# A change to a kernel

A Trainium2 kernel in Tile for eight cores. Each change is traced through the code before it is run; then its result is given, and at the end why.

## The inputs

From the reference program:

~~~python
kernel_name = 'mk_decoder_preln_d1_seqx_r2_029c3d'
~~~

The reference program's inputs, by name, type and shape, before any split over the cores:

~~~text
x: bfloat16 [4, 1024, 512]
ctx_1024: bfloat16 [4, 1024, 512]
L0_attn_Wqkv: bfloat16 [512, 1536]
L0_attn_bqkv: bfloat16 [1536]
L0_attn_Wout: bfloat16 [512, 512]
L0_attn_bout: bfloat16 [512]
L0_xattn_wq: bfloat16 [512, 512]
L0_xattn_bq: bfloat16 [512]
L0_xattn_wk: bfloat16 [512, 512]
L0_xattn_bk: bfloat16 [512]
L0_xattn_wv: bfloat16 [512, 512]
L0_xattn_bv: bfloat16 [512]
L0_xattn_wo: bfloat16 [512, 512]
L0_xattn_bo: bfloat16 [512]
L0_xattn_pos_bias: bfloat16 [1024, 1024]
L0_xattn_gamma: bfloat16 [512]
L0_xattn_beta: bfloat16 [512]
L0_xattn_w1: bfloat16 [512, 2048]
L0_xattn_b1: bfloat16 [2048]
L0_xattn_w2: bfloat16 [2048, 512]
L0_xattn_b2: bfloat16 [512]
L0_ffn_w1: bfloat16 [2048, 512]
L0_ffn_conv_w: bfloat16 [2048, 1, 3]
L0_ffn_conv_b: bfloat16 [2048]
L0_ffn_w2: bfloat16 [512, 2048]
~~~

## The kernel

This version passes the check below.

~~~python
import math
import numpy as np
import concourse.tile as tile
from concourse import mybir, bass
from concourse.masks import make_identity
from concourse.libnrt import PhysicalAddress, get_dma_mask_from_physical, logical_to_physical_core_id
AF = mybir.ActivationFunctionType
ALU = mybir.AluOpType
AX = mybir.AxisListType
BF = mybir.dt.bfloat16
F16 = mybir.dt.float16
F32 = mybir.dt.float32
E = mybir.EngineType
G8 = [list(range(8))]
NH = 16
HALF = 512
EPS = 1e-5
B8 = ("core_a", "core_b", "hbm")
def input_shard_spec():
    return {
        "x": (("core_a", "core_b"), "hbm", None),
        "ctx_1024": (("core_a", "core_b"), "hbm", None),
        "L0_xattn_pos_bias": ("hbm", None),
        "L0_ffn_w1": (B8, None),
        "L0_ffn_w2": (None, B8),
    }
def _slopes():
    start = 2 ** (-2 ** (-(math.log2(NH) - 3)))
    return np.asarray([start**i for i in range(NH)], np.float32)
def _alibi_table():
    d = np.abs(np.arange(1024) - 511).astype(np.float32)
    return np.exp(-_slopes()[:, None] * d[None, :])
def _core_table():
    t = np.zeros((2, 128, 2 + 32 + 128), np.float32)
    sl = _slopes()
    tok = np.arange(128)[:, None] + 128 * np.arange(4)[None, :]
    for hf in range(2):
        t[hf, :, 0] = 1.0 if hf == 1 else 0.0
        t[hf, :, 1] = 1.0 if hf == 0 else 0.0
        for a in range(4):
            for b in range(4):
                t[hf, :, 2 + a * 8 + b] = 1.0 if abs(a - b) >= 2 else 0.0
                ga, gb = 4 * hf + a, 4 * (1 - hf) + b
                t[hf, :, 2 + a * 8 + 4 + b] = 1.0 if abs(ga - gb) >= 2 else 0.0
        up, dn = 511.5 - tok, tok + 0.5
        dq, dk = (up, dn) if hf == 0 else (dn, up)
        t[hf, :, 34:98] = np.exp(-dq[:, :, None] * sl).reshape(128, 64)
        t[hf, :, 98:162] = np.exp(-dk[:, :, None] * sl).reshape(128, 64)
    return t
def weave(chains, skew):
    n = max(len(c) for c in chains) + skew * (len(chains) - 1)
    for t in range(n):
        for a, c in enumerate(chains):
            i = t - skew * a
            if 0 <= i < len(c) and c[i] is not None:
                c[i]()
def kernel(tc, ins, outs):
    with tc.manual_schedule(engines={E.PE, E.Activation, E.DVE, E.Pool}):
        _body(tc, ins, outs)
def _body(tc, ins, outs):
    import ml_dtypes
    from contextlib import ExitStack
    nc = tc.nc
    pe, dve, act, pool, sp = nc.tensor, nc.vector, nc.scalar, nc.gpsimd, nc.sync
    alib_d = nc.inline_tensor(_alibi_table().astype(ml_dtypes.bfloat16), name="alibi_tab")
    core_d = nc.inline_tensor(_core_table(), name="core_tab")
    hf_sp = sp.partition_id() % 2
    def mm(out, lhsT, rhs, start, stop, **kw):
        pe.matmul(out, lhsT=lhsT, rhs=rhs, start=start, stop=stop, skip_group_check=True, **kw)
    def p2p(cc, out, in_, sem, arm, rank):
        lg = arm.logical
        ph = logical_to_physical_core_id(lg - lg % 8 + rank, arm.node_id_4)
        tgt = PhysicalAddress.from_phys(ph, node_id=arm.node_id_4)
        cc.remote_dma(out, in_, remote_sem=sem, pid=tgt.pnc, routing_id=tgt.rid,
                      dma_engine_mask=get_dma_mask_from_physical(int(arm) % 128, ph))
    with ExitStack() as top:
        cp = top.enter_context(tc.sbuf_pool(name="const", bufs=1))
        rp0 = top.enter_context(tc.sbuf_pool(name="rp0", bufs=1, side="right"))
        midst = ExitStack()
        mp = midst.enter_context(tc.sbuf_pool(name="mid", bufs=1, side="right"))
        st_s = ExitStack()
        stp = st_s.enter_context(tc.sbuf_pool(name="start", bufs=1, side="right"))
        pa = ExitStack()
        ap_ = pa.enter_context(tc.sbuf_pool(name="attn", bufs=1))
        psA = pa.enter_context(tc.psum_pool(name="psA", bufs=1))
        ident = cp.tile([128, 128], BF, name="ident")
        make_identity(nc, ident[:])
        nhalf = cp.tile([128, 1], F32, name="nhalf")
        pool.memset(nhalf[:], -0.5)
        warm = cp.tile([128, 512], BF, name="warm")
        dve.memset(warm[:].bitcast(F32), 0.0)
        wps = psA.tile([128, 512], F32, name="wps", tag="acc0", bufs=1)
        for i in range(14):
            mm(wps[:], warm[:, 0:128], warm[:], True, True)
        x_t = mp.tile([128, 4, 512], BF, name="x_t")
        xv = ins["x"][0].rearrange("(g p) d -> p g d", p=128)
        for g in range(4):
            sp.dma_start(out=x_t[:, g, :], in_=xv[:, g, :])
        wqkv = stp.tile([128, 4, 1536], BF, name="wqkv")
        wqkv_v = ins["L0_attn_Wqkv"].rearrange("(c p) n -> p c n", p=128)
        for j in (1, 0, 2):
            sp.dma_start(out=wqkv[:, :, 512 * j:512 * j + 512], in_=wqkv_v[:, :, 512 * j:512 * j + 512])
        vrow = cp.tile([60, 128], BF, name="vrow")
        o = 0
        for nm, n in (("L0_attn_bqkv", 12), ("L0_xattn_bq", 4), ("L0_xattn_bv", 4), ("L0_xattn_gamma", 4), ("L0_xattn_beta", 4), ("L0_xattn_b1", 16), ("L0_ffn_conv_b", 16)):
            act.dma_start(out=vrow[o:o + n, :], in_=ins[nm].rearrange("(j p) -> j p", p=128))
            o += n
        crow = cp.tile([16, 128, 3], BF, name="crow")
        act.dma_start(out=crow[:], in_=ins["L0_ffn_conv_w"].rearrange("(j p) o t -> j p (o t)", p=128))
        w1n = mp.tile([128, 2, 512], BF, name="w1n")
        sp.dma_start(out=w1n[:], in_=ins["L0_ffn_w1"].rearrange("(a p) d -> p a d", p=128))
        w2n = mp.tile([128, 4, 256], BF, name="w2n")
        sp.dma_start(out=w2n[:], in_=ins["L0_ffn_w2"].rearrange("(a p) d -> p a d", p=128))
        al = []
        def load_al(hp):
            t = ap_.tile([128, 2, 896], BF, name="al", bufs=4)
            src = bass.AP(alib_d[:].tensor, 1024 * 2 * hp, [[1, 128], [1024, 2], [1, 896]])
            sp.dma_start(out=t[:], in_=src)
            al.append(t)
        for hp in range(2):
            load_al(hp)
        ctab = cp.tile([128, 162], F32, name="ctab")
        sp.dma_start(out=ctab[:].rearrange("p (o k) -> p o k", o=1), in_=core_d[:].rearrange("h p k -> p h k")[:, bass.ds(hf_sp, 1), :])
        for hp in range(2, 4):
            load_al(hp)
        wout = mp.tile([128, 4, 512], BF, name="wout")
        sp.dma_start(out=wout[:], in_=ins["L0_attn_Wout"].rearrange("(c p) n -> p c n", p=128))
        pw = mp.tile([128, 4, 3, 128], BF, name="pw")
        pbv = ins["L0_xattn_pos_bias"]
        sp.dma_start(out=pw[:, 0, 0, :], in_=pbv[0:128, 384:512])
        sp.dma_start(out=pw[:, 3, 2, :], in_=pbv[384:512, 512:640])
        for a in range(4):
            lo, hi = max(a - 1, 0), min(a + 1, 3)
            sp.dma_start(out=pw[:, a, lo - a + 1:hi - a + 2, :],
                         in_=pbv[128 * a:128 * a + 128, bass.ds(hf_sp * 512 + 128 * lo, 128 * (hi - lo + 1))])
        xw = {}
        for nm in ("wk", "wq", "wv"):
            xw[nm] = mp.tile([128, 4, 512], BF, name="x_" + nm)
            sp.dma_start(out=xw[nm][:], in_=ins["L0_xattn_" + nm].rearrange("(c p) n -> p c n", p=128))
        ctxt = mp.tile([128, 4, 512], BF, name="ctxt")
        sp.dma_start(out=ctxt[:], in_=ins["ctx_1024"][0].rearrange("(g p) d -> p g d", p=128))
        rows = cp.tile([1, 4, 512], BF, name="rows")
        for k, nm in enumerate(("L0_attn_bout", "L0_xattn_bo", "L0_xattn_b2", "L0_xattn_bv")):
            sp.dma_start(out=rows[:, k, :], in_=ins[nm].rearrange("(o n) -> o n", o=1))
        gb_b = cp.tile([128, 2, 512], BF, name="gb_b")
        for k, nm in enumerate(("gamma", "beta")):
            sp.dma_start(out=gb_b[:, k, :], in_=ins["L0_xattn_" + nm].rearrange("(o n) -> o n", o=1).broadcast_to([128, 512]))
        ones_row = cp.tile([1, 128], BF, name="ones_row")
        dve.memset(ones_row[:], 1.0)
        onesf = cp.tile([128, 128], F32, name="onesf")
        dve.memset(onesf[:], 1.0)
        vpo = ap_.tile([128, 4, NH, 33], BF, name="vpo")
        dve.memset(vpo[:, :, :, 32:33], 1.0)
        vpr = ap_.tile([128, 4, NH, 33], BF, name="vpr")
        vps = ap_.tile([128, 4, NH, 33], BF, name="vps")
        ident32 = cp.tile([128, 128], F32, name="ident32")
        pool.tensor_copy(ident32[:], ident[:])
        mk = mp.tile([128, 3, 128], BF, name="mk")
        pool.memset(mk[:], 1.0)
        pool.affine_select(out=mk[:, 0, :], in_=mk[:, 0, :], pattern=[[1, 128]], compare_op=ALU.is_gt, fill=0.0, base=0, channel_multiplier=-1)
        pool.affine_select(out=mk[:, 2, :], in_=mk[:, 2, :], pattern=[[-1, 128]], compare_op=ALU.is_gt, fill=0.0, base=0, channel_multiplier=1)
        def ln_small(src, tag, nb=True):
            d = {}
            def s1():
                d["st"] = cp.tile([128, 6], F32, name="st", bufs=4)
                dve.bn_stats(d["st"][:], src())
            def s2():
                d["mv"] = cp.tile([128, 2], F32, name="mv", bufs=4)
                dve.bn_aggr(d["mv"][:], d["st"][:])
            def s3():
                d["ve"] = cp.tile([128, 1], F32, name="ve", bufs=4)
                dve.tensor_scalar(d["ve"][:], d["mv"][:, 1:2], EPS, None, ALU.add)
                d["rs"] = cp.tile([128, 1], F32, name="rs", bufs=4)
                pool.tensor_tensor(d["rs"][:], d["ve"][:], nhalf[:], ALU.pow)
            def s4():
                if nb:
                    d["nb"] = cp.tile([128, 1], F32, name="nb", bufs=4)
                    dve.scalar_tensor_tensor(d["nb"][:], d["mv"][:, 0:1], -1.0, d["rs"][:], ALU.mult, ALU.mult)
            return d, [s1, s2, s3, s4]
        xnT = stp.tile([128, 4, 512], BF, name="xnT")
        kTo = ap_.tile([128, 4, 512], BF, name="kTo")
        kTr = ap_.tile([128, 4, 512], BF, name="kTr")
        qT = ap_.tile([128, 4, 512], BF, name="qT")
        def ln1_chain(g):
            d, ch = ln_small(lambda: x_t[:, g, :], "a", nb=False)
            def norm():
                d["xn"] = stp.tile([128, 512], BF, name="xn", bufs=2)
                dve.tensor_scalar(d["xn"][:], x_t[:, g, :], d["mv"][:, 0:1], d["rs"][:], ALU.subtract, ALU.mult)
            def tp():
                pt = d["pt"] = psA.tile([128, 4, 128], BF, name="pt", tag="mm", bufs=2)
                for c in range(4):
                    pe.transpose(pt[:, c, :], d["xn"][:, 128 * c:128 * c + 128], ident[:])
            def ev():
                act.copy(xnT[:, :, 128 * g:128 * g + 128], d["pt"][:])
            return ch[:3] + [None, norm, tp, ev]
        weave([ln1_chain(g) for g in range(4)], 2)
        vcol = cp.tile([128, 60], F32, name="vcol")
        pt = psA.tile([128, 60], BF, name="ptv", tag="mm", bufs=2)
        pe.transpose(pt[:], vrow[:], ident[0:60, 0:60])
        dve.tensor_copy(vcol[:], pt[:])
        bqk, bqx, gam_c, bet_c, b1_c = vcol[:, 0:12], vcol[:, 12:16], vcol[:, 20:24], vcol[:, 24:28], vcol[:, 28:44]
        convb_c = vcol[:, 44:60]
        bvb = cp.tile([128, 4], BF, name="bvb")
        dve.tensor_copy(bvb[:], vcol[:, 8:12])
        def proj(kind, j):
            d = {}
            def a(c0):
                def f():
                    if c0 == 0:
                        d["ps"] = psA.tile([128, 512], F32, name="ps", tag="mm", bufs=2)
                    for c in (c0, c0 + 1):
                        if kind == "v":
                            mm(d["ps"][:], xnT[:, c, 128 * j:128 * j + 128], wqkv[:, c, 1024:1536], c == 0, c == 3)
                        else:
                            o = 512 if kind == "k" else 0
                            mm(d["ps"][:], wqkv[:, c, o + 128 * j:o + 128 * j + 128], xnT[:, c, :], c == 0, c == 3)
                return f
            def e():
                if kind == "v":
                    dve.tensor_copy(vpo[:, j, :, 0:32], d["ps"][:].rearrange("p (h d) -> p h d", h=NH))
                else:
                    o, dst = (4, kTo) if kind == "k" else (0, qT)
                    if kind == "q" and j == 0:
                        act.activation(dst[:, j, :], d["ps"][:], AF.Identity, bias=bqk[:, o + j:o + j + 1])
                    else:
                        dve.tensor_scalar(dst[:, j, :], d["ps"][:], bqk[:, o + j:o + j + 1], None, ALU.add)
            return [a(0), a(2), e]
        for f in proj("k", 0) + proj("q", 0):
            f()
        wsum = cp.tile([128, 2], F32, name="wsum")
        junk = stp.tile([128, 1024], BF, name="junk")
        act.activation(junk[:], w1n[:].rearrange("p a b -> p (a b)"), AF.Abs, accum_out=wsum[:, 0:1])
        act.activation(junk[:], w2n[:].rearrange("p a b -> p (a b)"), AF.Abs, accum_out=wsum[:, 1:2])
        wsg = cp.tile([128, 8, 2], F32, name="wsg")
        with tc.collective(replica_groups=G8, shared_outs=[wsg[:]], sems=1, stream="s0") as cc:
            inc = cc.remote_dma_broadcast_einops(wsg[:], wsum[:], remote_sem=cc.sems[0], repeat="R p f -> S p R f")
            cc.wait_inc(cc.sems[0], inc, acquire=[wsg[:]])
        from collections import defaultdict
        sched = defaultdict(list)
        def at(step, *fs):
            sched[step] += fs
        for g in range(4):
            at(g, *proj("v", g))
        for i, (kd, j) in enumerate((("k", 1), ("q", 1), ("k", 2), ("k", 3), ("q", 2), ("q", 3))):
            fs = proj(kd, j)
            st0 = (4, 6, 8, 10, 12, 24)[i]
            at(st0, fs[0])
            at(st0 + 1, fs[1], fs[2])
        def xch(part):
            def f():
                js = slice(2 * part, 2 * part + 2)
                outs_ = [kTr[:, js, :]] + ([vpr[:]] if part == 0 else [])
                with tc.collective(replica_groups=G8, shared_outs=outs_, sems=2, stream="kv%d" % part) as cc:
                    for arm in tc.SwitchCoreId([E.Pool]):
                        r = arm.logical % 8
                        p2p(cc, kTr[:, js, :], kTo[:, js, :], cc.sems[0], arm, r ^ 1)
                        if part == 0:
                            p2p(cc, vpr[:], vpo[:], cc.sems[1], arm, r ^ 1)
                    cc.wait_inc(cc.sems[0], 16, acquire=[kTr[:, js, :]])
                    if part == 0:
                        cc.wait_inc(cc.sems[1], 16, acquire=[vpr[:]])
            return f
        at(6, xch(0))
        at(12, xch(1))
        wmean = cp.tile([128, 2], F32, name="wmean")
        winv = cp.tile([128, 2], F32, name="winv")
        w1s = mp.tile([128, 4, 256], BF, name="w1s")
        w2s = mp.tile([128, 2, 512], BF, name="w2s")
        w1q = rp0.tile([128, 4, 8, 256], BF, name="w1q")
        w2q = cp.tile([128, 8, 2, 512], BF, name="w2q")
        wst = cp.tile([128, 2], F32, name="wst")
        wd = {}
        def wq0():
            dve.tensor_reduce(wst[:], wsg[:].rearrange("p r f -> p f r"), AX.X, ALU.add)
        def wq1():
            psw = psA.tile([128, 2], F32, name="psw", tag="mm", bufs=2)
            mm(psw[:], onesf[:], wst[:], True, True)
            dve.tensor_scalar(wmean[:], psw[:], 1.0 / (2048 * 512), 1e-5, ALU.mult, ALU.max)
            dve.reciprocal(winv[:], wmean[:])
        def wq2(k, part):
            def f():
                src = (w1n, w2n)[k][:].rearrange("p a b -> p (a b)")
                if part == 0:
                    wd[k] = mp.tile([128, 1024], F16, name="qt1", bufs=1)
                    dve.tensor_scalar(wd[k][:], src, winv[:, k:k + 1], 1536.0, ALU.mult, ALU.add)
                else:
                    dve.tensor_scalar(src, wd[k][:], 1536.0, -1.0, ALU.subtract, ALU.max)
                    dve.tensor_scalar(src, src, 1.0, None, ALU.min)
            return f
        def wtr(k):
            d = {}
            def a(i):
                def f():
                    if i == 0:
                        d["pt"] = psA.tile([128, 8, 128], BF, name="ptw", tag="mm", bufs=2)
                    for n in range(4 * i, 4 * i + 4):
                        src = w1n[:, n % 2, 128 * (n // 2):128 * (n // 2) + 128] if k == 0 else w2n[:, n % 4, 128 * (n // 4):128 * (n // 4) + 128]
                        pe.transpose(d["pt"][:, n, :], src, ident[:])
                return f
            def e():
                dst = w1s if k == 0 else w2s
                dve.tensor_copy(dst[:].rearrange("p a b -> p (a b)"), d["pt"][:].rearrange("p a b -> p (a b)"))
            return [a(0), a(1), e]
        def wbc():
            with tc.collective(replica_groups=G8, shared_outs=[w1q[:], w2q[:]], sems=1, stream="s1") as cc:
                i1 = cc.remote_dma_broadcast_einops(w1q[:], w1s[:], remote_sem=cc.sems[0], repeat="R p a f -> S p a R f")
                i2 = cc.remote_dma_broadcast_einops(w2q[:], w2s[:], remote_sem=cc.sems[0], repeat="R p a f -> S p R a f")
                cc.wait_inc(cc.sems[0], i1 + i2, acquire=[w1q[:], w2q[:]])
        gk = ctab[:, 98:162].rearrange("p (a h) -> p a h", a=4)
        fq = ctab[:, 34:98].rearrange("p (a h) -> p a h", a=4)
        def vsc(g):
            def f():
                dve.tensor_tensor(vps[:, g, :, :], vpr[:, g, :, :], gk[:, g, :].unsqueeze(2).broadcast_to([128, NH, 33]), ALU.mult)
            return f
        ewT = cp.tile([128, 6, 3, 128], BF, name="ewT")
        cf8 = cp.tile([8, 512], BF, name="cf8")
        wmx = cp.tile([128, 4], F32, name="wmx")
        cc_t = cp.tile([128, 4], F32, name="cc_t")
        c8 = cp.tile([128, 4, 8], BF, name="c8")
        def ew1():
            for a in range(4):
                pool.tensor_tensor(pw[:, a, :, :], pw[:, a, :, :], mk[:], ALU.mult)
            pool.tensor_scalar(pw[:, 0, 0, :], pw[:, 0, 0, :], ctab[:, 0:1], None, ALU.mult)
            pool.tensor_scalar(pw[:, 3, 2, :], pw[:, 3, 2, :], ctab[:, 1:2], None, ALU.mult)
        def ew2_(a):
            def f():
                dve.tensor_reduce(wmx[:, a:a + 1], pw[:, a, :, :].rearrange("p n j -> p (n j)"), AX.X, ALU.max)
            return f
        def ew2b():
            dve.tensor_scalar(wmx[:], wmx[:], 0.0, -1.0, ALU.max, ALU.mult)
            act.activation(cc_t[:], wmx[:], AF.Exp)
        ew2 = [ew2_(0), ew2_(1), ew2_(2), ew2_(3), ew2b]
        def ew3(a):
            def f():
                act.activation(pw[:, a, :, :], pw[:, a, :, :], AF.Exp, bias=wmx[:, a:a + 1])
                if a == 0:
                    pool.tensor_scalar(pw[:, 0, 0, :], pw[:, 0, 0, :], ctab[:, 0:1], None, ALU.mult)
                if a == 3:
                    pool.tensor_scalar(pw[:, 3, 2, :], pw[:, 3, 2, :], ctab[:, 1:2], None, ALU.mult)
            return f
        def ew4(a):
            d = {}
            def f():
                d["pt"] = psA.tile([128, 3, 128], BF, name="pt3", tag="mm", bufs=2)
                for n in range(3):
                    pe.transpose(d["pt"][:, n, :], pw[:, a, n, :], ident[:])
            def e():
                v = ewT[:, a, 2, :]
                dst = bass.AP(v.tensor, v.offset, [v.ap[0], [256, 3], [1, 128]])
                dve.tensor_copy(dst, d["pt"][:])
            return [f, e]
        def ew5a():
            dve.tensor_tensor(c8[:], ctab[:, 2:34].rearrange("p (a b) -> p a b", a=4), cc_t[:].unsqueeze(2).broadcast_to([128, 4, 8]), ALU.mult)
        def ew5b():
            pt = psA.tile([8, 4, 128], BF, name="pt4", tag="mm", bufs=2)
            for a in range(4):
                pe.transpose(pt[:, a, :], c8[:, a, :], ident[:])
            dve.tensor_copy(cf8[:], pt[:].rearrange("p a t -> p (a t)"))
        ew5 = [ew5a, ew5b]
        rout = cp.tile([1, 512], BF, name="rout")
        convwf = cp.tile([128, 3, 16], F32, name="convwf")
        def misc1a():
            ps = wd["r"] = psA.tile([1, 512], F32, name="psr", tag="mm", bufs=2)
            for c in range(3):
                mm(ps[:], bvb[:, c:c + 1], wout[:, c, :], c == 0, False)
        def misc1b():
            ps = wd["r"]
            mm(ps[:], bvb[:, 3:4], wout[:, 3, :], False, False)
            mm(ps[:], ones_row[:, 0:1], rows[:, 0, :], False, True)
            dve.tensor_copy(rout[:], ps[:])
        misc1 = [misc1a, misc1b]
        dcv = cp.tile([128, 16, 3, 128], BF, name="dcv")
        def dcvf(i):
            def f():
                dve.tensor_scalar(dcv[:, i // 3, i % 3, :], ident[:], convwf[:, i % 3, i // 3:i // 3 + 1], None, ALU.mult)
            return f
        def misc2():
            pt = psA.tile([128, 3, 16], BF, name="ptc", tag="mm", bufs=2)
            for t in range(3):
                pe.transpose(pt[:, t, :], crow[:, :, t], ident[0:16, 0:16])
            dve.tensor_copy(convwf[:], pt[:])
        def al_rev(hp, g):
            v = al[hp][:, :, 128 * g:128 * g + 512]
            (p0, p1), (h0, h1), _ = v.ap
            return bass.AP(v.tensor, v.offset + 511, [[p0, p1], [h0, h1], [-1, 512]])
        ao = mp.tile([128, 4, 512], BF, name="ao")
        aoT = mp.tile([128, 4, 512], BF, name="aoT")
        isq = 1.0 / math.sqrt(32.0)
        at(0, ew1)
        at(9, wq0)
        at(11, wq1)
        for i in range(4):
            at(14 + i, vsc(i))
        for i, (k, p_) in enumerate(((0, 0), (0, 1), (1, 0), (1, 1))):
            at(18 + i, wq2(k, p_))
        for k in range(2):
            fs = wtr(k)
            for i in range(3):
                at(24 + 3 * k + i, fs[i])
        at(30, wbc)
        for i in range(5):
            at(22 + i, ew2[i])
        for a in range(4):
            at(29 + 2 * a, ew3(a))
            fs = ew4(a)
            at(34 + 2 * a, fs[0])
            at(35 + 2 * a, fs[1])
        at(36, ew5[0])
        at(43, ew5[1])
        at(44, misc1[0])
        at(45, misc1[1])
        at(47, misc2)
        for i in range(48):
            at(49 + i // 4, dcvf(i))
        units = [(0, 0), (1, 0), (2, 0), (3, 0), (0, 1), (4, 0), (1, 1), (5, 0), (2, 1), (6, 0), (3, 1), (7, 0), (4, 1), (5, 1), (6, 1), (7, 1)]
        steps = [(hp, sd, g) for hp, sd in units for g in range(4)]
        accs, oss, pms = {}, {}, {}
        def aot(c):
            d = {}
            def f():
                d["pt"] = psA.tile([128, 4, 128], BF, name="pta", tag="mm", bufs=2)
                for a in range(4):
                    pe.transpose(d["pt"][:, a, :], ao[:, a, 128 * c:128 * c + 128], ident[:])
            def e():
                dve.tensor_copy(aoT[:, c, :], d["pt"][:].rearrange("p a t -> p (a t)"))
            return [f, e]
        def pv(i):
            hp, sd, g = steps[i]
            if g == 0:
                accs[hp, sd] = psA.tile([128, 4, 2, 33], F32, name="acc%d" % sd, bufs=1)
            acc, v = accs[hp, sd], (vpo, vps)[sd]
            for a in range(4):
                for r in range(2):
                    mm(acc[:, a, r, :], pms[i][:, r, 128 * a:128 * a + 128], v[:, g, 2 * hp + r, :], g == 0 and a == 0 and r == 0, g == 3)
            if g == 3:
                if sd == 0:
                    oss[hp] = ap_.tile([128, 4, 2, 33], F32, name="oS", bufs=5)
                    dve.tensor_copy(oss[hp][:], acc[:])
                else:
                    os_ = oss[hp]
                    tmp = ap_.tile([128, 4, 2, 33], F32, name="tmp", bufs=2)
                    dve.tensor_tensor(tmp[:], acc[:], fq[:, :, 2 * hp:2 * hp + 2].unsqueeze(3).broadcast_to([128, 4, 2, 33]), ALU.mult)
                    dve.tensor_tensor(os_[:], os_[:], tmp[:], ALU.add)
                    rc = ap_.tile([128, 4, 2], F32, name="rc", bufs=2)
                    dve.reciprocal(rc[:], os_[:, :, :, 32])
                    dve.tensor_tensor(ao[:, :, 64 * hp:64 * hp + 64].rearrange("p a (r d) -> p a r d", r=2), os_[:, :, :, 0:32],
                                      rc[:].unsqueeze(3).broadcast_to([128, 4, 2, 32]), ALU.mult)
                    if hp % 2 == 1:
                        fs = aot(hp // 2)
                        st0 = min(i + 8, 62) if hp < 7 else 99
                        at(st0, fs[0])
                        at(st0 + 1, fs[1])
        LAG = 3
        for i, (hp, sd, g) in enumerate(steps):
            j, r0 = hp // 2, 2 * (hp % 2)
            kk = (kTo, kTr)[sd]
            sc = psA.tile([128, 2, 512], F32, name="sc", bufs=2)
            for r in range(2):
                rr = 32 * (r0 + r)
                mm(sc[:, r, :], kk[rr:rr + 32, j, 128 * g:128 * g + 128], qT[rr:rr + 32, j, :], True, True, tile_position=(rr, 0))
            pr = ap_.tile([128, 2, 512], BF, name="pr", bufs=5)
            act.activation(pr[:], sc[:], AF.Exp, scale=isq)
            for f in sched.pop(i, ()):
                f()
            if sd == 0:
                pm = ap_.tile([128, 2, 512], BF, name="pm", bufs=4)
                dve.tensor_tensor(pm[:], pr[:], al_rev(hp, g), ALU.mult)
                pms[i] = pm
                if g == 3 and hp + 4 < 8:
                    load_al(hp + 4)
            else:
                pms[i] = pr
            if i == 10:
                st_s.close()
            if i >= LAG:
                pv(i - LAG)
        for i in range(len(steps) - LAG, len(steps)):
            pv(i)
        sched.clear()
        pa.close()
        late = top.enter_context(tc.sbuf_pool(name="late", bufs=1, reuse_waits="tile"))
        psB = top.enter_context(tc.psum_pool(name="psB", bufs=1, reuse_waits="tile"))
        def bank(shape=(128, 512), dt=F32):
            return psB.tile(list(shape), dt, name="mmb", tag="mm", bufs=8)
        wst_ = ExitStack()
        wp = wst_.enter_context(tc.sbuf_pool(name="wp", bufs=1, reuse_waits="tile"))
        af_s = ExitStack()
        bp = af_s.enter_context(tc.sbuf_pool(name="aft", bufs=1, reuse_waits="tile"))
        x1 = late.tile([128, 4, 512], F32, name="x1")
        x2 = late.tile([128, 4, 512], F32, name="x2")
        xqT = late.tile([128, 4, 512], BF, name="xqT")
        w1 = wp.tile([128, 4, 2048], BF, name="w1")
        sp.dma_start(out=w1[:], in_=ins["L0_xattn_w1"].rearrange("(c p) n -> p c n", p=128))
        wo = wp.tile([128, 4, 512], BF, name="wo")
        sp.dma_start(out=wo[:], in_=ins["L0_xattn_wo"].rearrange("(c p) n -> p c n", p=128))
        embT = mp.tile([128, 4, 512], BF, name="embT")
        def op_chain(a):
            ts = slice(128 * a, 128 * a + 128)
            d = {}
            e, ch = ln_small(lambda: d["ps"][:], "b")
            def mpre():
                ps = d["ps"] = bank()
                for c in range(3):
                    mm(ps[:], aoT[:, c, ts], wout[:, c, :], c == 0, False)
                mm(ps[:], ones_row[:], rout[:], False, False)
                mm(ps[:], ident[:], x_t[:, a, :], False, False)
            def m0():
                mm(d["ps"][:], aoT[:, 3, ts], wout[:, 3, :], False, True)
            def cpx():
                act.copy(x1[:, a, :], d["ps"][:])
            def norm():
                e["xn"] = bp.tile([128, 512], BF, name="xnb", bufs=2)
                act.activation(e["xn"][:], d["ps"][:], AF.Identity, bias=e["nb"][:], scale=e["rs"][:])
            def em():
                e["em"] = bp.tile([128, 512], BF, name="em", bufs=2)
                dve.tensor_tensor(e["em"][:], e["xn"][:], ctxt[:, a, :], ALU.add)
            def tp():
                e["pt"] = bank((128, 4, 128), BF)
                for c in range(4):
                    pe.transpose(e["pt"][:, c, :], e["em"][:, 128 * c:128 * c + 128], ident[:])
            def ev():
                act.copy(embT[:, :, ts], e["pt"][:])
            return mpre, [m0, lambda: (cpx(), ch[0]()), ch[1], ch[2], ch[3], norm, em, tp, ev]
        opc = [op_chain(a) for a in range(4)]
        for a in range(2):
            opc[a][0]()
        pt3 = bank((128, 4, 128), BF)
        for a in range(4):
            pe.transpose(pt3[:, a, :], ao[:, a, 384:512], ident[:])
        for h in range(2):
            (act.copy, dve.tensor_copy)[h](aoT[:, 3, 256 * h:256 * h + 256], pt3[:, 2 * h:2 * h + 2, :].rearrange("p a t -> p (a t)"))
        for a in range(2, 4):
            opc[a][0]()
        weave([c[1] for c in opc], 1)
        kmx = cp.tile([128, 4], F32, name="kmx")
        kmr = cp.tile([128, 4], F32, name="kmr")
        kps = [bank() for m in range(4)]
        for h in range(2):
            hs_ = slice(256 * h, 256 * h + 256)
            for m in range(4):
                for c in range(4):
                    mm(kps[m][:, hs_], xw["wk"][:, c, 128 * m:128 * m + 128], embT[:, c, hs_], h == 0 and c == 0, c == 3)
                if h == 1:
                    dve.tensor_reduce(kmx[:, m:m + 1], kps[m][:], AX.X, ALU.max)
        with tc.collective(replica_groups=G8, shared_outs=[kmr[:]], sems=1, stream="s2") as cc:
            for arm in tc.SwitchCoreId([E.Pool]):
                p2p(cc, kmr[:], kmx[:], cc.sems[0], arm, (arm.logical % 8) ^ 1)
            cc.wait_inc(cc.sems[0], 16, acquire=[kmr[:]])
        sg = bp.tile([128, 4, 512], BF, name="sg")
        bqh = cp.tile([128, 4], F32, name="bqh")
        dve.tensor_scalar(bqh[:], bqx, 0.5, None, ALU.mult)
        oneh = bp.tile([128, 4, 4], BF, name="oneh")
        dve.memset(oneh[:], 0.0)
        for b in range(4):
            dve.memset(oneh[:, b, b:b + 1], 1.0)
        xe = bp.tile([128, 4, 2, 512], BF, name="xe")
        xh = bp.tile([128, 2, 2, 512], BF, name="xh")
        pool.memset(xh[:], 0.0)
        s8 = bp.tile([8, 2, 512], BF, name="s8")
        for m in range(4):
            ps = bank()
            for c in range(4):
                mm(ps[:], xw["wq"][:, c, 128 * m:128 * m + 128], embT[:, c, :], c == 0, c == 3)
            act.activation(sg[:, m, :], ps[:], AF.Tanh, bias=bqh[:, m:m + 1], scale=0.5)
            dve.tensor_scalar(sg[:, m, :], sg[:, m, :], 0.5, 0.5, ALU.mult, ALU.add)
        BO = (0, 3, 1, 2)
        pvs = {}
        for b in BO:
            ps = pvs[b] = bank()
            for c in range(4):
                mm(ps[:], embT[:, c, 128 * b:128 * b + 128], xw["wv"][:, c, :], c == 0, False)
            mm(ps[:], ones_row[:], rows[:, 3, :], False, True)
        km = cp.tile([128, 4], F32, name="km")
        dve.tensor_tensor(km[:], kmx[:], kmr[:], ALU.max)
        dve.tensor_scalar(km[:], km[:], -1.0, None, ALU.mult)
        ekT = bp.tile([128, 4, 512], BF, name="ekT")
        for m in range(4):
            act.activation(ekT[:, m, :], kps[m][:], AF.Exp, bias=km[:, m:m + 1])
        spb = None
        pte = {}
        for b in BO:
            pte[b] = bank((128, 4, 128), BF)
            for m in range(4):
                pe.transpose(pte[b][:, m, :], ekT[:, m, 128 * b:128 * b + 128], ident[:])
            src = pte[b][:].rearrange("p m t -> p (m t)")
            act.copy(xe[:, b, 1, :], src)
            dve.tensor_tensor(xe[:, b, 0, :], xe[:, b, 1, :], pvs[b][:], ALU.mult)
        with tc.collective(replica_groups=G8, shared_outs=[xh[:]], sems=1, stream="s3") as cc:
            for arm in tc.SwitchCoreId([E.Pool]):
                r = arm.logical % 8
                if r % 2 == 0:
                    p2p(cc, xh[:, 0, :, :], xe[:, 3, :, :], cc.sems[0], arm, r ^ 1)
                else:
                    p2p(cc, xh[:, 1, :, :], xe[:, 0, :, :], cc.sems[0], arm, r ^ 1)
            cc.wait_inc(cc.sems[0], 16, acquire=[xh[:]])
        spb = [bank((4, 512)) for _ in range(2)]
        for i, b in enumerate(BO):
            for k in range(2):
                mm(spb[k][:], oneh[:, b, :], xe[:, b, k, :], i == 0, i == 3)
        act.copy(s8[0:4, 0, :], spb[0][:])
        act.copy(s8[0:4, 1, :], spb[1][:])
        with tc.collective(replica_groups=G8, shared_outs=[s8[4:8, :, :]], sems=1, stream="s3b") as cc:
            for arm in tc.SwitchCoreId([E.Pool]):
                r = arm.logical % 8
                p2p(cc, s8[4:8, :, :], s8[0:4, :, :], cc.sems[0], arm, r ^ 1)
            cc.wait_inc(cc.sems[0], 16, acquire=[s8[4:8, :, :]])
        for a in range(4):
            pool.tensor_tensor(x1[:, a, :], x1[:, a, :], gb_b[:, 1, :], ALU.add)
        nd = {}
        for k in (1, 0):
            for m in range(4):
                ps = nd[m, k] = bank()
                ms = slice(128 * m, 128 * m + 128)
                for b in range(4):
                    lo, hi = max(0, b - 1), min(3, b + 1)
                    mm(ps[:, 128 * lo:128 * hi + 128], xe[:, b, k, ms], ewT[:, b + 1, lo - b + 1:hi - b + 2, :].rearrange("p n t -> p (n t)"), b == 0, False)
        yT = bp.tile([128, 4, 512], BF, name="yT")
        rds = {}
        for k in (1, 0):
            for m in range(4):
                ps = nd[m, k]
                ms = slice(128 * m, 128 * m + 128)
                mm(ps[:, 0:128], xh[:, 0, k, ms], ewT[:, 0, 2, :], False, False)
                mm(ps[:, 384:512], xh[:, 1, k, ms], ewT[:, 5, 0, :], False, False)
                mm(ps[:], s8[:, k, ms], cf8[:], False, True)
                if k == 1:
                    rds[m] = bp.tile([128, 512], F32, name="rd%d" % m)
                    if m == 0:
                        dve.reciprocal(rds[m][:], ps[:])
                    else:
                        act.activation(rds[m][:], ps[:], AF.Ln)
        for m in (1, 2, 3):
            act.activation(rds[m][:], rds[m][:], AF.Exp, scale=-1.0)
        for m in range(4):
            dve.tensor_tensor(rds[m][:], rds[m][:], sg[:, m, :], ALU.mult)
            dve.tensor_tensor(yT[:, m, :], rds[m][:], nd[m, 0][:], ALU.mult)
        aT = wp.tile([128, 4, 512], BF, name="aT")
        def half_t(src, pt, a):
            for c in range(4):
                pe.transpose(pt[:, c, 128 * (a % 2):128 * (a % 2) + 128], src[:, 128 * c:128 * c + 128], ident[:])
        hp_ = {}
        def wo_chain(a):
            ts = slice(128 * a, 128 * a + 128)
            d = {}
            e, ch = ln_small(lambda: d["ps"][:], "c")
            def m0():
                ps = d["ps"] = bank()
                for c in range(4):
                    mm(ps[:], yT[:, c, ts], wo[:, c, :], c == 0, False)
                mm(ps[:], ones_row[:], rows[:, 1, :], False, False)
                for c in range(4):
                    mm(ps[:, 128 * c:128 * c + 128], embT[:, c, ts], ident[:], False, c == 3)
            def norm():
                e["zn"] = wp.tile([128, 512], BF, name="zn", bufs=4)
                act.activation(e["zn"][:], d["ps"][:], AF.Identity, bias=e["nb"][:], scale=e["rs"][:])
            def tp():
                if a % 2 == 0:
                    hp_[a // 2] = bank((128, 4, 256), BF)
                half_t(e["zn"], hp_[a // 2], a)
            def ev():
                if a % 2 == 1:
                    pt = hp_[a // 2]
                    for c in range(4):
                        dst = aT[:, c, 256 * (a // 2):256 * (a // 2) + 256]
                        if c % 2 == 0:
                            dve.tensor_scalar(dst, pt[:, c, :], gam_c[:, c:c + 1], bet_c[:, c:c + 1], ALU.mult, ALU.add)
                        else:
                            act.activation(dst, pt[:, c, :], AF.Identity, bias=bet_c[:, c:c + 1], scale=gam_c[:, c:c + 1])
            return [m0, ch[0], ch[1], ch[2], ch[3], norm, tp, ev]
        weave([wo_chain(a) for a in range(4)], 2)
        af_s.close()
        midst.close()
        ff_s = ExitStack()
        fp1 = ff_s.enter_context(tc.sbuf_pool(name="ff1", bufs=1, reuse_waits="tile"))
        w2 = fp1.tile([128, 16, 512], BF, name="w2")
        sp.dma_start(out=w2[:], in_=ins["L0_xattn_w2"].rearrange("(c p) n -> p c n", p=128))
        h1T = fp1.tile([128, 16, 512], BF, name="h1T")
        for h in range(2):
            hs_ = slice(256 * h, 256 * h + 256)
            for m2 in range(8):
                ps = bank()
                for k in range(2):
                    m = 2 * m2 + k
                    for c in range(4):
                        mm(ps[:, 256 * k:256 * k + 256], w1[:, c, 128 * m:128 * m + 128], aT[:, c, hs_], k == 0 and c == 0, c == 3)
                m = 2 * m2
                act.activation(h1T[:, m, hs_], ps[:, 0:256], AF.Relu, bias=b1_c[:, m:m + 1])
                dve.tensor_scalar(h1T[:, m + 1, hs_], ps[:, 256:512], b1_c[:, m + 1:m + 2], 0.0, ALU.add, ALU.max)
        hpq = {}
        s1536 = cp.tile([128, 1], F32, name="s1536")
        dve.memset(s1536[:], 1536.0)
        def sm1(nm, n=1):
            return cp.tile([128, n], F32, name=nm, bufs=4)
        def f1_chain(a):
            ts = slice(128 * a, 128 * a + 128)
            d = {}
            e, ch = ln_small(lambda: d["ps"][:], "d")
            e2, ch2 = ln_small(lambda: x2[:, a, :], "e", nb=False)
            def m0():
                ps = d["ps"] = bank()
                for c in range(16):
                    mm(ps[:], h1T[:, c, ts], w2[:, c, :], c == 0, False)
                mm(ps[:], ones_row[:], rows[:, 2, :], False, False)
                for c in range(4):
                    mm(ps[:, 128 * c:128 * c + 128], aT[:, c, ts], ident[:], False, c == 3)
            def norm():
                d["t1"] = fp1.tile([128, 512], BF, name="t1d", bufs=2)
                act.activation(d["t1"][:], d["ps"][:], AF.Identity, bias=e["nb"][:], scale=e["rs"][:])
            def gm():
                d["t2"] = fp1.tile([128, 512], BF, name="t2d", bufs=2)
                dve.tensor_tensor(d["t2"][:], d["t1"][:], gb_b[:, 0, :], ALU.mult)
            def ad():
                dve.tensor_tensor(x2[:, a, :], d["t2"][:], x1[:, a, :], ALU.add)
            def mxn():
                d["mx"] = sm1("mx", 2)
                dve.tensor_reduce(d["mx"][:, 0:1], x2[:, a, :], AX.X, ALU.max)
                dve.tensor_reduce(d["mx"][:, 1:2], x2[:, a, :], AX.X, ALU.min)
            def amx():
                t = d["dd"] = sm1("dd", 2)
                dve.tensor_scalar(t[:], d["mx"][:], e2["mv"][:, 0:1], None, ALU.subtract)
                d["am"] = sm1("am")
                dve.scalar_tensor_tensor(d["am"][:], t[:, 1:2], -1.0, t[:, 0:1], ALU.mult, ALU.max)
            def scl():
                d["iv"] = sm1("iv")
                t = sm1("ivt")
                dve.tensor_scalar(t[:], d["am"][:], e2["rs"][:], 1e-5, ALU.mult, ALU.max)
                dve.tensor_scalar(d["iv"][:], t[:], 1.0 / 127.0, None, ALU.mult)
                r = sm1("ivr")
                dve.reciprocal(r[:], d["iv"][:])
                d["s"] = sm1("sq")
                dve.tensor_tensor(d["s"][:], r[:], e2["rs"][:], ALU.mult)
                m = sm1("smn")
                dve.tensor_tensor(m[:], e2["mv"][:, 0:1], d["s"][:], ALU.mult)
                d["b"] = sm1("sb")
                dve.tensor_scalar(d["b"][:], m[:], -1.0, 1536.0, ALU.mult, ALU.add)
            def q1():
                d["q16"] = fp1.tile([128, 512], F16, name="q16", bufs=2)
                act.activation(d["q16"][:], x2[:, a, :], AF.Identity, bias=d["b"][:], scale=d["s"][:])
            def q2():
                d["xq"] = fp1.tile([128, 512], BF, name="xq", bufs=2)
                dve.tensor_scalar(d["xq"][:], d["q16"][:], 1536.0, d["iv"][:], ALU.subtract, ALU.mult)
            def tp():
                if a % 2 == 0:
                    hpq[a // 2] = bank((128, 4, 256), BF)
                half_t(d["xq"], hpq[a // 2], a)
            def ev():
                if a % 2 == 1:
                    act.copy(xqT[:, :, 256 * (a // 2):256 * (a // 2) + 256], hpq[a // 2][:])
            c1 = [m0, ch[0], ch[1], ch[2], ch[3], norm, gm, ad, lambda: (ch2[0](), mxn()), lambda: (ch2[1](), ch2[2]()), amx, scl, q1, q2]
            return c1, [tp, ev]
        chs = [f1_chain(a) for a in range(4)]
        full = [chs[0][0] + chs[0][1], chs[1][0] + chs[1][1], chs[2][0], chs[3][0]]
        weave(full, 4)
        def w1q_l(c, m):
            return w1q[:, c, m // 2, 128 * (m % 2):128 * (m % 2) + 128]
        fq_s = ExitStack()
        fp0 = fq_s.enter_context(tc.sbuf_pool(name="ffnh", bufs=1, reuse_waits="tile", side="right"))
        hs = fp0.tile([128, 16, 514], BF, name="hs")
        def hmm(h, m0, m1):
            hs_ = slice(256 * h, 256 * h + 256)
            for m2 in range(m0, m1):
                ps = bank()
                for k in range(2):
                    m = 2 * m2 + k
                    for c in range(4):
                        mm(ps[:, 256 * k:256 * k + 256], w1q_l(c, m), xqT[:, c, hs_], k == 0 and c == 0, c == 3)
                dst = hs[:, 2 * m2:2 * m2 + 2, 1 + 256 * h:257 + 256 * h]
                src = ps[:].rearrange("p (k t) -> p k t", k=2)
                if m2 % 2:
                    dve.tensor_scalar(dst, src, wmean[:, 0:1], None, ALU.mult)
                else:
                    act.activation(dst, src, AF.Copy, scale=wmean[:, 0:1])
        hmm(0, 0, 5)
        for a in (2, 3):
            for f in chs[a][1]:
                f()
        hmm(0, 5, 8)
        halr = fp0.tile([128, 2, 4], BF, name="halr")
        dve.memset(halr[:], 0.0)
        edge = fp0.tile([128, 2, 4], BF, name="edge")
        dve.tensor_copy(edge[:, 0, :], xqT[:, :, 0])
        dve.tensor_copy(edge[:, 1, :], xqT[:, :, 511])
        with tc.collective(replica_groups=G8, shared_outs=[halr[:]], sems=1, stream="s4") as cc:
            for arm in tc.SwitchCoreId([E.Pool]):
                r = arm.logical % 8
                if r % 2 == 0:
                    p2p(cc, halr[:, 0, :], edge[:, 1, :], cc.sems[0], arm, r ^ 1)
                else:
                    p2p(cc, halr[:, 1, :], edge[:, 0, :], cc.sems[0], arm, r ^ 1)
            cc.wait_inc(cc.sems[0], 16, acquire=[halr[:]])
        hmm(1, 0, 8)
        ff_s.close()
        wst_.close()
        fp = top.enter_context(tc.sbuf_pool(name="ffn", bufs=1, reuse_waits="tile"))
        hal = fp0.tile([128, 4, 2], BF, name="hal")
        outf = outs[0].rearrange("b s d -> (b s) d").rearrange("(r a p) d -> p r a d", r=8, p=128)
        slT = fp.tile([128, 16, 512], BF, name="slT")
        D = {}
        def halo():
            dve.tensor_copy(hal[:], halr[:].rearrange("p s c -> p c s"))
            psh = bank((128, 16, 2))
            for m in range(16):
                for c in range(4):
                    mm(psh[:, m, :], w1q_l(c, m), hal[:, c, :], m == 0 and c == 0, c == 3)
            dve.tensor_scalar(hs[:, :, 0], psh[:, :, 0], wmean[:, 0:1], None, ALU.mult)
            dve.tensor_scalar(hs[:, :, 513], psh[:, :, 1], wmean[:, 0:1], None, ALU.mult)
        def conv(h):
            d = D[h] = {}
            hs_ = slice(256 * h, 256 * h + 256)
            st = []
            def mmf(m2):
                def f():
                    ps = bank((128, 2, 256))
                    for k in range(2):
                        m = 2 * m2 + k
                        for t in range(3):
                            mm(ps[:, k, :], dcv[:, m, t, :], hs[:, m, 256 * h + t:256 * h + t + 256], k == 0 and t == 0, t == 2)
                    for k in range(2):
                        m = 2 * m2 + k
                        act.activation(slT[:, m, hs_], ps[:, k, :], AF.Silu, bias=convb_c[:, m:m + 1])
                return f
            def red(i):
                def f():
                    mx = fp.tile([128, 256], BF, name="mx", bufs=3)
                    dve.tensor_reduce(mx[:], slT[:, 4 * i:4 * i + 4, hs_].rearrange("p m t -> p t m"), AX.X, ALU.max, apply_absolute_value=True)
                    if i:
                        mn = fp.tile([128, 256], BF, name="mn", bufs=2)
                        dve.tensor_tensor(mn[:], d["mx"][:], mx[:], ALU.max)
                        mx = mn
                    d["mx"] = mx
                return f
            for m2 in range(8):
                st.append(mmf(m2))
                if m2 % 2:
                    st.append(red(m2 // 2))
            return st
        def scale(h):
            d = D[h]
            pt = bank((128, 2, 128), BF)
            for n in range(2):
                pe.transpose(pt[:, n, :], d["mx"][:, 128 * n:128 * n + 128], ident[:])
            am = sm1("amf", 2)
            dve.tensor_reduce(am[:], pt[:], AX.X, ALU.max)
            iv = sm1("ivf", 2)
            dve.tensor_scalar(iv[:], am[:], 1e-5, 1.0 / 127.0, ALU.max, ALU.mult)
            sc1 = sm1("scf", 2)
            dve.reciprocal(sc1[:], iv[:])
            dg = fp.tile([128, 2, 128], F32, name="dg", bufs=2)
            for n in range(2):
                dve.tensor_scalar(dg[:, n, :], ident32[:], sc1[:, n:n + 1], None, ALU.mult)
            osc = d["osc"] = sm1("osc", 2)
            dve.tensor_scalar(osc[:], iv[:], wmean[:, 1:2], None, ALU.mult)
            pb_ = bank((128, 256))
            mm(pb_[:], onesf[:], dg[:].rearrange("p n t -> p (n t)"), True, True)
            sB = d["sB"] = fp.tile([128, 256], F32, name="sB", bufs=2)
            act.copy(sB[:], pb_[:])
            d["q"] = fp.tile([128, 16, 256], BF, name="qT", bufs=2)
        MAG = 12582912.0
        def quant(h, m2):
            d = D[h]
            t = fp.tile([128, 2, 256], F32, name="qt", bufs=4)
            eng = pool if m2 in (3, 6) else dve
            eng.tensor_tensor(t[:], slT[:, 2 * m2:2 * m2 + 2, 256 * h:256 * h + 256], d["sB"][:].unsqueeze(1).broadcast_to([128, 2, 256]), ALU.mult)
            def e():
                dve.tensor_scalar(d["q"][:, 2 * m2:2 * m2 + 2, :], t[:], MAG, MAG, ALU.add, ALU.subtract)
            return e
        def out_(h, n):
            d = D[h]
            a = 2 * h + n
            ps = bank()
            for m in range(16):
                mm(ps[:], d["q"][:, m, 128 * n:128 * n + 128], w2q[:, m // 2, m % 2, :], m == 0, m == 15)
            ot = fp.tile([128, 512], BF, name="ot", bufs=4)
            dve.scalar_tensor_tensor(ot[:], ps[:], d["osc"][:, n:n + 1], x2[:, a, :], ALU.mult, ALU.add)
            og = fp.tile([128, 8, 512], BF, name="og", bufs=2)
            with tc.collective(replica_groups=G8, shared_outs=[og[:]], sems=1, stream="o%d" % a) as cc:
                inc = cc.remote_dma_broadcast_einops(og[:], ot[:], remote_sem=cc.sems[0], repeat="R p f -> S p R f")
                cc.wait_inc(cc.sems[0], inc, acquire=[og[:]])
            sp.dma_start(out=outf[:, :, a, :], in_=og[:])
        def quants(h, ms, dl):
            for m2 in ms:
                dl.append(quant(h, m2))
                if len(dl) > 2:
                    dl.pop(0)()
        halo()
        for f in conv(0):
            f()
        c1 = conv(1)
        for f in c1[:6]:
            f()
        scale(0)
        dl = []
        quants(0, range(0, 3), dl)
        for f in c1[6:9]:
            f()
        quants(0, range(3, 6), dl)
        for f in c1[9:]:
            f()
        quants(0, range(6, 8), dl)
        for f in dl:
            f()
        scale(1)
        out_(0, 0)
        dl = []
        quants(1, range(8), dl)
        for f in dl:
            f()
        out_(0, 1)
        out_(1, 0)
        out_(1, 1)
        fq_s.close()
~~~

## The check

Each version is built for the chip and then run in the instruction-level simulator with its race detector on. The run must end, and the outputs must be finite and agree with the reference within bounds. A version can fail by a data race, a semaphore race, a deadlock, NaN or inf, wrong values, a read of memory that it has not written, or a refusal by the build. The simulator fills memory that was never written with NaN and refuses most reads of bytes that still belong to an earlier tile. Tile gives a tile its slot at its first write; tiles of one tag take their slots in the order in which the code first writes them, while other ready work may be reordered; a deadlock over slots is found when the kernel is built.

## Change 1, to the kernel above

~~~diff
--- before.py
+++ after.py
@@ -874,9 +874,15 @@
             dve.scalar_tensor_tensor(ot[:], ps[:], d["osc"][:, n:n + 1], x2[:, a, :], ALU.mult, ALU.add)
             og = fp.tile([128, 8, 512], BF, name="og", bufs=2)
             with tc.collective(replica_groups=G8, shared_outs=[og[:]], sems=1, stream="o%d" % a) as cc:
-                inc = cc.remote_dma_broadcast_einops(og[:], ot[:], remote_sem=cc.sems[0], repeat="R p f -> S p R f")
-                cc.wait_inc(cc.sems[0], inc, acquire=[og[:]])
-            sp.dma_start(out=outf[:, :, a, :], in_=og[:])
+                for arm in tc.SwitchCoreId([E.Pool, E.SP]):
+                    r = arm.logical % 8
+                    if r == 0:
+                        sp.dma_start(out=outf[:, 0, a, :], in_=ot[:])
+                        cc.wait_entry_barrier(synchronizes=[])
+                        cc.wait_inc(cc.sems[0], 16 * 7, acquire=[og[:]])
+                        sp.dma_start(out=outf[:, 1:8, a, :], in_=og[:, 1:8, :])
+                    else:
+                        p2p(cc, og[:, r, :], ot[:], cc.sems[0], arm, 0)
         def quants(h, ms, dl):
             for m2 in ms:
                 dl.append(quant(h, m2))
~~~

### Trace

1. The diff has one hunk, in `out_(h, n)`. The broadcast into `og`, the common `wait_inc` and the full store are removed. A `SwitchCoreId([E.Pool, E.SP])` replaces them. Arm 0 stores `ot` to `outf[:, 0, a, :]`, waits on the entry barrier, waits for 112 on `cc.sems[0]`, and stores `og[:, 1:8, :]`. Arms 1 to 7 send `ot` to rank 0's `og[:, r, :]`. Tags `ot` (4 slots) and `og` (2 slots), the stream names and `shared_outs` stay.

2. Shapes. `outf` is "p r a d", so `outf[:, 0, a, :]` is [128, 512], matching `ot`. `outf[:, 1:8, a, :]` is [128, 7, 512], matching `og[:, 1:8, :]`. For r = 1, 4 and 7 the destination is `og[:, r, :]`, [128, 512] BF, the shape and dtype of `ot`. The store is a plain SP copy without a cast. Each `out_` call covers the rows of its own a = 0, 1, 2, 3, so no two stores on core 0 overlap, and rank 0 is disjoint from 1:8.

3. Addressing. Does `p2p` accept rank 0 from a far core? It computes `lg - lg % 8 + rank`, which is 0 within the group for every arm, and takes the mask from `int(arm) % 128` and the target. Nothing in the helper restricts the target to `r ^ 1`. The internals of `get_dma_mask_from_physical` and `logical_to_physical_core_id` are not printed.

4. Semaphore count. Each send carries one `remote_sem`, and the passing code waits for 16 after one `p2p`. Seven senders give 7 × 16 = 112 = `16 * 7`. The Trainium skill's DMA page warns that an intermediate value does not tell which bytes landed; here the wait takes the whole total, so every sender's 16 must be in. Each `out_` opens its own collective, "o0" to "o3". Could a fast sender's increment for a = 1 fill the wait for a = 0? The streams differ by name; whether that separates their counts, the printed code does not show.

5. Is every byte that is read written? Core 0 reads `og` ranks 1 to 7, and each is named by one sender. Rank 0 of `og` is never written, and it is never read either, since the store begins at 1. On cores 1 to 7 `og` is not read at all. `ot` is written by `dve.scalar_tensor_tensor` immediately before, and both the local store and the sends read it.

6. Slot reuse. `ot` has four slots for four calls, so no send can be overtaken by a rewrite. `og` has two: a = 2 takes the slot of a = 0. Could core 5 send for a = 2 while core 0 still stores a = 0? The third `og` is a local output of collective "o2" on core 0 through `shared_outs=[og[:]]`; its readiness must follow the store that reads the old slot, and Tile tracks that dependency. The senders' `p2p` then depends on that readiness as in the earlier collectives.

7. Core 0 sends nothing, so no remote DMA of its own would take the entry barrier. `cc.wait_entry_barrier(synchronizes=[])` takes it explicitly, with an empty list because core 0 writes no peer. The local `ot` store before it touches only local memory. Cores 1 to 7 never wait on `cc.sems[0]`, but their copies receive no increments, so nothing is left unconsumed there.

8. Is the SP store ordered behind the arrival? Issue order alone would not order SP against another engine. `acquire=[og[:]]` makes the wait the producer of `og`, and `og[:, 1:8, :]` reads those bytes; E.SP is in the switch, so the arm exists on that engine. How the collective places the wait across two engines is not printed. No cycle appears: the senders need core 0's readiness, and core 0 needs the senders.

9. Which outputs are filled? Before, every core stored all eight ranks into `outs[0]`. Now only core 0 writes, and cores 1 to 7 leave theirs untouched. Were the tensor shared by all cores, the earlier version would have had eight unordered writers, so copies per core are likely. If the check reads every copy, seven would hold NaN. The printed code has no output specification and does not say which copy is compared.

10. Forecast. Core 0's result is traced complete and ordered. The riskiest new access is the SP read of `og[:, 1:8, :]`, closed by `cc.wait_inc(cc.sems[0], 16 * 7, acquire=[og[:]])`. The main remaining risk is unwritten outputs on cores 1 to 7, which would surface as NaN; next is the handling of waits inside an arm. The explicit barrier line fits a gather to one core, so a pass is narrowly the likelier result.

Verdict before the run: it passes the check (chance of passing: 56 in 100).

### Result

The version deadlocked.

~~~text
concourse.bass_interp.DeadlockException: Deadlock detected!
 Core 1 deadlocked waiting for Sem121 (DMAHOSTGEN0_88), sem=96 is_ge 112 in instruction I-39120
 Core 1 deadlocked waiting for Sem97 (barrier_Pool_Activation_PE_DVE_SP_release), sem=0 is_ge 1 in instruction I-25655
~~~

## Why change 1 failed

Another version passed the same check. Against the failing version:

~~~diff
--- before.py
+++ after.py
@@ -877,9 +877,13 @@
                 for arm in tc.SwitchCoreId([E.Pool, E.SP]):
                     r = arm.logical % 8
                     if r == 0:
+                        lg = arm.logical
+                        me = int(arm) % 128
+                        n_in = sum(bin(get_dma_mask_from_physical(logical_to_physical_core_id(lg + q, arm.node_id_4), me)).count("1") for q in range(1, 8))
+                        if a == 0 and lg < 9: print("NIN", lg, me, n_in, [bin(get_dma_mask_from_physical(logical_to_physical_core_id(lg + q, arm.node_id_4), me)) for q in range(1, 8)])
                         sp.dma_start(out=outf[:, 0, a, :], in_=ot[:])
                         cc.wait_entry_barrier(synchronizes=[])
-                        cc.wait_inc(cc.sems[0], 16 * 7, acquire=[og[:]])
+                        cc.wait_inc(cc.sems[0], n_in, acquire=[og[:]])
                         sp.dma_start(out=outf[:, 1:8, a, :], in_=og[:, 1:8, :])
                     else:
                         p2p(cc, og[:, r, :], ot[:], cc.sems[0], arm, 0)
~~~

The rule comes from the message and the repair: a `p2p` send adds to the receiver's `remote_sem` as many counts as its `dma_engine_mask` has engines, and that number depends on the pair of cores.

`p2p` passes `get_dma_mask_from_physical(int(arm) % 128, ph)`. The change sends with it from seven ranks to rank 0 and announces `16 * 7` = 112. The message shows `sem=96 is_ge 112` for core 1, on `DMAHOSTGEN0_88`. The repair below changes only the announced count and passes, so at least one of the seven masks has fewer than 16 engines; the message does not give the split. `wait_inc` itself executes nothing. On core 0 the later SP read of `og[:, 1:8, :]` waits for the announced count, and 112 never comes. The barrier release at `sem=0` is likely a consequence. The message does not name the `out_` call.

The passing kernel used `p2p` only towards `r ^ 1`, where 16 is met. Its eight-core broadcast announced the returned `inc`.

The repair sums `bin(...).count("1")` over the seven masks and waits for `n_in`. This corrects the count, so it is a cure; the `print` is inert.

On a chip (not run) the same masks would likely hang too, but the Trainium skill's DMA page describes full counts of 16 and not masked remote sends, so this stays unclear.

The trace in hindsight. Step 4 went wrong at "Seven senders give 7 × 16 = 112 = `16 * 7`." The 16 was seen only between `r` and `r ^ 1`, and was carried over to six other senders unchecked. Step 3 quoted the mask and asked only whether the address was legal. The printed `dma_engine_mask=`, computed from both the source and the target, should have raised the question of how many engines each pair gets. Step 10 repeats the error when it calls the SP read of `og[:, 1:8, :]` closed by the wait for `16 * 7`.

Step 7 says that cores 1 to 7 have nothing left to wait for. The join pads arms with a smaller announced total up to the largest, and announced counts are waited for at the end. Step 1's "waits for 112" in arm 0 is loose as well: `wait_inc` only declares, and the store that reads `og` waits.

Step 10's main remaining risk, unwritten outputs on cores 1 to 7, stands unchanged in the passing version, so the check does not object to it.

To carry over. When a point-to-point remote send with a mask computed from source and target is pointed at new partners, recount the increments per pair from the mask's engines instead of reusing the 16 that held for the old partner.
